# A change to a kernel

A Trainium2 kernel in raw Bass. Each change is traced through the code before it is run; then its result is given, and at the end why.

## The inputs

From the reference program:

~~~python
kernel_name = 'mk_gnn_resnorm_d4_gnn_r64_590b6a'
~~~

The reference program's inputs, by name, type and shape:

~~~text
x: float32 [50000, 256]
src: int32 [25000]
dst: int32 [25000]
edge_type_16: int32 [25000]
edge_type_24: int32 [25000]
edge_weight: float32 [25000]
L0_gnn_W: float32 [256, 512]
L0_gnn_gamma: float32 [256]
L0_gnn_beta: float32 [256]
L1_gnn_W1: float32 [16, 64, 4, 4]
L1_gnn_root1: float32 [256, 256]
L1_gnn_bias1: float32 [256]
L1_gnn_W2: float32 [16, 64, 4, 4]
L1_gnn_root2: float32 [256, 256]
L1_gnn_bias2: float32 [256]
L2_gnn_relation_emb: float32 [24, 256]
L2_gnn_fc_w: float32 [256, 512]
L2_gnn_fc_b: float32 [256]
L3_gnn_W1: float32 [256, 256]
L3_gnn_b1: float32 [256]
L3_gnn_W2: float32 [256, 256]
L3_gnn_b2: float32 [256]
~~~

## The kernel

This version passes the check below. Parts that the changes do not touch are left out, as marked.

~~~python
from contextlib import ExitStack
import numpy as np
import concourse.bass as bass
from concourse import mybir
F32 = mybir.dt.float32
BF16 = mybir.dt.bfloat16
F16 = mybir.dt.float16
I32 = mybir.dt.int32
ALU = mybir.AluOpType
ACT = mybir.ActivationFunctionType
AX = mybir.AxisListType
P = 128
# ... lines 13 to 15 left out
RING = 8
# ... lines 17 to 21 left out
ITEMS = ITEM_CHUNKS * P
R1, R2 = 16, 24
GROUP = 32
# ... lines 25 to 29 left out
LOAD, STORE, LAST = range(3)
# ... lines 31 to 36 left out
        self.groups = sb(f"{name}_groups", [1, 1], I32)
# ... lines 38 to 40 left out
def at(group, offset):
    return group * RING + offset, offset % RING, group + offset // RING
class Phase:
    def __init__(self, nc, name):
        self.nc, self.name, self.sems, self.ctx = nc, name, [], ExitStack()
    def __enter__(self):
        self.ctx.__enter__()
        return self
    def sem(self, name):
        s = self.ctx.enter_context(self.nc.semaphore(f"{self.name}_{name}"))
        self.sems.append(s)
        return s
    def pool_dma_sem(self, name):
        return self.nc.alloc_semaphore(f"{self.name}_{name}")
    def sb(self, name, shape, dt):
        return self.ctx.enter_context(self.nc.sbuf_tensor(f"{self.name}_{name}", shape, dt))
    def ps(self, name, shape, dt=F32):
        return self.ctx.enter_context(self.nc.psum_tensor(f"{self.name}_ps_{name}", shape, dt))
    def __exit__(self, *error):
        if error[0] is None:
            for s in self.sems:
                self.nc.gpsimd.sem_clear(s)
            self.nc.all_engine_barrier()
        return self.ctx.__exit__(*error)
def row_of(eng, graph, field, item):
# ... lines 66 to 110 stand in the diff
        pool.memset(gathered[:, slot, :], 0.0).then_inc(s["g_zeroed"], 1)
    pool.wait_ge(s["g_zeroed"], RING)
    if gathered.shape[2] > D:
        for slot in range(RING):
            pool.memset(gathered[:, slot, D:], 1.0).then_inc(s["g_zeroed"], 1)
        pool.wait_ge(s["g_zeroed"], 2 * RING)
    def gather(item, slot):
        pool.tensor_copy(index[:, slot, :], graph.meta[:, bass.ds(item, 1), OTHER].bitcast(I32))\
            .then_inc(s["index_copied"], 1)
        pool.wait_ge(s["index_copied"], item + 1)
        pool.sem_inc(s["passed"], 1)
        pool.indirect_dma_start(gathered[:, slot, 0:D], None, source[0:N_NODES, :],
                                bass.IndirectOffsetOnAxis(ap=index[:, slot, :], axis=0),
                                bounds_check=limit, oob_is_err=False).then_inc(s["in_g"][slot], 16)
    for k in range(RING):
        gather(k, k)
    groups = load_groups(pool, graph)
    with pool.Fori(0, groups) as g:
        for k in range(RING):
            item, slot, _ = at(g, k)
# ... lines 131 to 138 stand in the diff
    s["in_x"] = [ph.sem(f"in_x{k}") for k in range(RING)]
    s["in_g"] = [ph.pool_dma_sem(f"in_g{k}") for k in range(RING)]
    s["stored"] = [ph.sem(f"stored{k}") for k in range(RING)]
    if residual:
        s["in_res"] = [ph.sem(f"in_res{k}") for k in range(RING)]
        s["res_done"] = ph.sem("res_done")
    s["name"], s["x_done"], s["g_last"] = ph.name, x_done, g_done
    return s
class Chain:
    def __init__(self, eng, sem):
        self.eng, self.sem, self.count = eng, sem, 0
    def step(self, instruction):
        self.count += 1
        instruction.then_inc(self.sem, 1)
        self.eng.wait_ge(self.sem, self.count)
class Constants:
    def __init__(self, sb):
        self.iota16 = sb("iota16", [P, TILES + 1], F16)
        self.iota = sb("iota", [P, TILES + 1], F32)
        self.iota_kind = sb("iota_kind", [P, K3], F32)
        self.item_id = sb("item_id", [P, ITEM_CHUNKS], F32)
# ... lines 160 to 168 left out
        self.before = sb("before", [P, P], BF16)
        self.not_before = sb("not_before", [P, P], BF16)
def make_constants(nc, c):
    with Phase(nc, "const") as ph:
        made, numbered, spared = ph.sem("made"), ph.sem("numbered"), ph.sem("spared")
        with nc.Block() as block:
# ... lines 175 to 181 left out
            def _(pool):
# ... lines 183 to 190 left out
                pool.sem_inc(numbered, 1)
# ... lines 192 to 202 left out
def sort_edges(nc, c, arrays, graphs, item_records):
    src, dst, kind16, kind24, weight = arrays
    HALF = RING // 2
    with Phase(nc, "sort") as ph:
# ... lines 207 to 222 left out
        s_in, s_dve, s_keys = ph.sem("in"), ph.sem("dve"), ph.sem("keys")
        s_hot, s_hist, s_start = ph.sem("hot"), ph.sem("hist"), ph.sem("start")
        s_hot2, s_rank, s_read, s_empty = ph.sem("hot2"), ph.sem("rank"), ph.sem("read"), ph.sem("empty")
        s_int, s_split, s_placed = ph.sem("int"), ph.sem("split"), ph.sem("placed")
        s_staged, s_freed, s_passed, s_rec, s_pads = (ph.sem(n) for n in ("staged", "freed", "passed", "rec", "pads"))
# ... lines 228 to 231 left out
        with nc.Block() as block:
# ... lines 233 to 243 left out
            def _(dve):
# ... lines 245 to 259 left out
                def make(column, k, sem):
                    for o in range(2):
                        a = dve.snap(column + o * (EC + 1)) if not isinstance(column, int) else column + o * (EC + 1)
                        dve.tensor_scalar(onehot[0:EP, o, k, :], c.iota16[0:EP, :], flat(bucket)[:, bass.ds(a, 1)], None,
                                          ALU.is_equal).then_inc(sem, 1)
# ... lines 265 to 279 left out
                with dve.Fori(0, EC // RING) as g:
                    for half in range(2):
                        step = g * 2 + half
                        for q in range(HALF):
# ... lines 284 to 286 left out
                            for o in range(2):
                                a = dve.snap(column + o * (EC + 1))
                                dve.wait_ge(s_rank, column * 2 + (o + 1))
                                dve.scalar_tensor_tensor(junk[0:EP, o, :], c.iota[0:EP, :], flat(bucket)[:, bass.ds(a, 1)],
# ... lines 291 to 303 left out
            def _(act):
                act.wait_ge(s_rec, 1)
                with act.Fori(0, EC // RING) as g:
                    for half in range(2):
                        act.wait_ge(s_freed, g * 2 + half + 1)
                        act.sem_inc(s_passed, 1)
                        column = act.snap(g * RING + half * HALF)
                        act.copy(slot_rec[:, half], rec[:, :, bass.ds(column, HALF), :]).then_inc(s_staged, 1)
# ... lines 312 to 340 left out
            def _(pool):
# ... lines 342 to 345 left out
                pool.sem_inc(s_freed, 2)
                pool.wait_ge(s_pads, 32)
                pool.sem_inc(s_passed, 1)
                def scatter(step, half):
                    pool.wait_ge(s_staged, step + 1)
                    pool.sem_inc(s_passed, 1)
                    pool.wait_ge(s_placed, step + 1)
                    pool.sem_inc(s_passed, 1)
                    for q in range(HALF):
                        for o in range(2):
                            pool.indirect_dma_start(item_records[o][:],
                                                    bass.IndirectOffsetOnAxis(ap=place[:, half, o, q:q + 1], axis=0),
                                                    slot_rec[:, half, o, q, :], None).then_inc(s_out[half], 16)
                def free(half, lap):
                    pool.wait_ge(s_out[half], lap * out_per_half)
                    pool.sem_inc(s_freed, 1)
# ... lines 362 to 370 left out
def make_items(nc, c, graphs, item_records, item_rows):
    with Phase(nc, "items") as ph:
# ... lines 373 to 381 left out
        s_v, s_tab, s_out, s_in = ph.sem("v"), ph.sem("tab"), ph.sem("out"), ph.sem("in")
        KEEP = 3
        with nc.Block() as block:
            @block.vector
            def _(dve):
                chain = Chain(dve, s_v)
                for o in range(2):
                    b = graphs[o].buckets
                    n = TILES
                    for q in range(ITEM_CHUNKS):
                        item = c.item_id[:, q:q + 1]
                        chain.step(dve.tensor_scalar(junk[:, 0:n], b["end"][:, 0:n], item, 0.0, ALU.is_le, ALU.add,
# ... lines 394 to 401 left out
                    chain.step(dve.tensor_scalar(v[:, LOAD, :], tile_id[:, o, :], float(TILES - 1), float(P), ALU.min, ALU.mult))
# ... lines 403 to 405 left out
                    chain.step(dve.tensor_tensor(tmp2[:], v[:, LOAD, :], c.spare[:], ALU.subtract))
                    chain.step(dve.tensor_tensor(tmp2[:], tmp2[:], tmp[:], ALU.mult))
                    chain.step(dve.tensor_tensor(v[:, STORE, :], tmp2[:], c.spare[:], ALU.add))
# ... lines 409 to 431 left out
def pass_wait(eng, s, sem, value):
    eng.wait_ge(sem, value)
    eng.sem_inc(s["passed"], 1)
def one_hot(dve, c, graph, out, item, weight, sem):
    dve.tensor_scalar(out, c.iota[:, 0:P], graph.meta[:, bass.ds(item, 1), NODE],
                      weight, ALU.is_equal, ALU.mult).then_inc(sem, 1)
class Pair:
    def __init__(self, group, n):
        self.number = group * PAIRS + n
        self.item = group * RING + 2 * n
        self.slot = 2 * n % RING
        self.lap = group + n // PAIRS
        self.both = slice(self.slot, self.slot + 2)
    def each(self):
        return [(self.item + q, self.slot + q) for q in range(2)]
    def wait(self, eng, sem):
        eng.wait_ge(sem, self.number + 1)
    def wait_items(self, eng, sem):
        eng.wait_ge(sem, self.item + 2)
def run_pairs(eng, graph, steps):
    groups = load_groups(eng, graph)
    for n in range(-max(ahead for _, ahead in steps), 0):
        for step, ahead in steps:
            if n + ahead >= 0:
                step(Pair(0, n + ahead))
    with eng.Fori(0, groups) as g:
        for n in range(PAIRS):
            for step, ahead in steps:
                step(Pair(g, n + ahead))
class Norm:
    def __init__(self, ph, name, eps):
# ... lines 463 to 465 left out
        self.centred, self.squared, self.rooted, self.scaled, self.shifted = (
            ph.sem(f"{name}_{k}") for k in ("centred", "squared", "rooted", "scaled", "shifted"))
# ... lines 468 to 471 left out
    def spread(self, act, pair, values):
        pair.wait(act, self.centred)
        for _, k in pair.each():
            act.activation(self.junk[:, k % 2, :], values[:, k, :], ACT.Square, bias=self.minus_mean[:, k:k + 1],
                           accum_out=self.squares[:, k:k + 1]).then_inc(self.squared, 1)
        pair.wait_items(act, self.squared)
        act.activation(self.sd[:, pair.both], self.squares[:, pair.both], ACT.Sqrt, scale=1.0 / D, bias=self.eps[:])\
            .then_inc(self.rooted, 1)
    def invert(self, dve, pair):
        pair.wait(dve, self.rooted)
        dve.reciprocal(self.scale[:, pair.both], self.sd[:, pair.both]).then_inc(self.scaled, 1)
    def shift(self, dve, pair):
        pair.wait(dve, self.scaled)
        dve.tensor_tensor(self.bias[:, pair.both], self.minus_mean[:, pair.both], self.scale[:, pair.both], ALU.mult)\
            .then_inc(self.shifted, 1)
    def apply(self, act, s, pair, result, values):
        pass_wait(act, s, self.shifted, pair.number + 1)
        for _, k in pair.each():
            act.wait_ge(s["stored"][k], (pair.lap + 1) * 16)
            act.activation(result[:, k, :], values[:, k, :], ACT.Identity, scale=self.scale[:, k:k + 1],
                           bias=self.bias[:, k:k + 1]).then_inc(s["out_ready"], 1)
def mean_layer(nc, c, graph, w, gamma, beta, eps, x_in, x_out):
    with Phase(nc, "l0") as ph:
        x, gathered, agg_t, x_t, products, scaled, shifted, summed, result = (
            ph.sb(k, [P, RING, D], F32) for k in ("x", "gathered", "agg_t", "x_t", "products", "scaled", "shifted",
                                                  "summed", "result"))
        index = ph.sb("index", [P, RING, 1], I32)
        hot = ph.sb("hot", [P, RING, P], F32)
        ps_a = [ph.ps(f"a{k}", [P, 2 * D])[:, 0:D] for k in range(2)]
        ps_x = [ph.ps(f"x{k}", [P, 2 * D])[:, 0:D] for k in range(2)]
        ps_b = [ph.ps(f"b{k}", [P, 2 * D])[:, 0:D] for k in range(4)]
        s = ring_sems(ph, "summed")
        for k in ("g_done", "made", "a_done", "acc", "xt", "b_done", "products", "scaled", "shifted", "summed"):
            s[k] = ph.sem(k)
        inner, outer = Norm(ph, "inner", eps), Norm(ph, "outer", eps)
# ... lines 507 to 523 stand in the diff
                                                 graph.keep[:, bass.ds(j, 1)], ps_a[k % 2], ALU.mult, ALU.add)\
                            .then_inc(s["acc"], 1)
                        one_hot(dve, c, graph, hot[:, (k + 2) % RING, :], j + 2, graph.meta[:, bass.ds(j + 2, 1), WEIGHT],
                                s["made"])
                def centre_inner(pair):
# ... lines 529 to 535 stand in the diff
                    pair.wait(dve, inner.scaled)
                    for j, k in pair.each():
                        dve.wait_ge(s["scaled"], j + 1)
                        dve.scalar_tensor_tensor(shifted[:, k, :], scaled[:, k, :], inner.scale[:, k:k + 1], beta[:],
                                                 ALU.mult, ALU.add).then_inc(s["shifted"], 1)
                    for j, k in pair.each():
                        dve.wait_ge(s["shifted"], j + 1)
                        dve.scalar_tensor_tensor(summed[:, k, :], shifted[:, k, :], 0.0, x[:, k, :], ALU.max, ALU.add,
                                                 accum_out=outer.sum[:, k:k + 1]).then_inc(s["summed"], 1)
                def centre_outer(pair):
                    pair.wait_items(dve, s["summed"])
                    outer.centre(dve, pair)
                dve.memset(agg_t[:], 0.0).then_inc(s["zeroed"], 1)
                dve.memset(result[:], 0.0).then_inc(s["zeroed"], 1)
# ... lines 550 to 558 stand in the diff
                    for j, k in pair.each():
                        act.wait_ge(s["a_done"], j + 1)
                        act.copy(x_t[:, k, :], ps_x[k % 2]).then_inc(s["xt"], 1)
                def take(pair):
                    for j, k in pair.each():
# ... lines 564 to 572 stand in the diff
                    for j, k in pair.each():
                        pe.wait_ge(s["in_g"][k], (pair.lap + 1) * 16)
                        pe.wait_ge(s["made"], j + 1)
                        for f in range(2):
                            last = pe.matmul(ps_a[k % 2][:, f * P:(f + 1) * P], gathered[:, k, f * P:(f + 1) * P],
                                             hot[:, k, :], start=True, stop=True)
                        last.then_inc(s["g_done"], 1)
                        pe.wait_ge(s["in_x"][k], (pair.lap + 1) * 16)
                        for f in range(2):
                            last = pe.transpose(ps_x[k % 2][:, f * P:(f + 1) * P], x[:, k, f * P:(f + 1) * P], c.ident[:])
                        last.then_inc(s["a_done"], 1)
                def product(pair):
                    for j, k in pair.each():
                        pe.wait_ge(s["acc"], j + 2)
                        pe.wait_ge(s["xt"], j + 1)
                        for i in range(4):
                            left = agg_t if i < 2 else x_t
# ... lines 590 to 596 stand in the diff
        self.mv = ph.sb(f"{name}_mv", [P, 2, 2], F32)
        self.sd = ph.sb(f"{name}_sd", [P, 2], F32)
        self.rs = ph.sb(f"{name}_rs", [P, 2], F32)
        self.st, self.ag, self.dev, self.inv = (ph.sem(f"{name}_{k}") for k in ("st", "ag", "dev", "inv"))
    def moments(self, dve, s, values, j, p):
        dve.bn_stats(self.stats[:, p, :], values).then_inc(self.st, 1)
        pass_wait(dve, s, self.st, j + 1)
        dve.bn_aggr(self.mv[:, p, :], self.stats[:, p, :]).then_inc(self.ag, 1)
    def deviation(self, act, eps, j, p):
        act.wait_ge(self.ag, j + 1)
        act.activation(self.sd[:, p:p + 1], self.mv[:, p, 1:2], ACT.Sqrt, bias=eps[:]).then_inc(self.dev, 1)
    def inverse(self, dve, j, p):
        dve.wait_ge(self.dev, j + 1)
        dve.reciprocal(self.rs[:, p:p + 1], self.sd[:, p:p + 1]).then_inc(self.inv, 1)
    def apply(self, dve, out, values, p):
        return dve.tensor_scalar(out, values, self.mv[:, p, 0:1], self.rs[:, p:p + 1], ALU.subtract, ALU.mult)
def count_edges(nc, c, graph, node_rows):
    HALF = RING // 2
    with Phase(nc, "count") as ph:
        hot = ph.sb("hot", [P, RING, P], BF16)
        kind = ph.sb("kind", [P, RING, R1], BF16)
# ... lines 618 to 620 left out
        row = ph.sb("row", [P, 2, RING, P], F16)
# ... lines 622 to 627 left out
        s = {k: ph.sem(k) for k in ("made", "counted", "taken", "zeroed", "passed", "turned", "named", "named_out",
                                    "summed", "hot_t", "kind2", "looked", "own", "shared", "chain", "last")}
        row_in = [ph.sem(f"row{h}") for h in range(2)]
        with nc.Block() as block:
            @block.sync
            def _(sp):
# ... lines 634 to 637 left out
                for h in range(2):
                    sp.dma_start(row[:, h], node_rows[h * RING:(h + 1) * RING, :].partition_broadcast(P))\
                        .then_inc(row_in[h], 16)
                with sp.Fori(0, (groups + 1) // 2) as pair:
                    for h in range(2):
                        first = sp.snap((pair + 1) * 2 * RING + h * RING, min_val=0, max_val=ITEMS - RING)
                        sp.wait_ge(s["hot_t"], pair * 2 + (h + 1))
                        sp.dma_start(row[:, h], node_rows[bass.ds(first, RING), :].partition_broadcast(P))\
                            .then_inc(row_in[h], 16)
                for h in range(2):
                    sp.wait_ge(row_in[h], ((groups + 1) // 2 + 1) * 16)
                    sp.sem_inc(s["passed"], 1)
            @block.vector
            def _(dve):
                def kinds(out, item, n):
                    return dve.tensor_tensor(out, graph.meta[:, bass.ds(item, n), KIND].unsqueeze(2).broadcast_to([P, n, R1]),
                                             c.iota[:, 0:R1].unsqueeze(1).broadcast_to([P, n, R1]), ALU.is_equal)
                def make(item, half):
                    for q in range(HALF):
                        dve.tensor_scalar(hot[:, half * HALF + q, :], c.iota16[:, 0:P],
                                          graph.meta[:, bass.ds(item + q, 1), NODE], None, ALU.is_equal)
                    kinds(kind[:, half * HALF:(half + 1) * HALF, :], item, HALF).then_inc(s["made"], 1)
# ... lines 660 to 669 left out
                dve.sem_inc(s["passed"], 1)
# ... lines 671 to 673 left out
                last.then_inc(s["summed"], 1)
                def look(j, g, h, lap):
                    dve.wait_ge(row_in[h], (lap + 1) * 16)
                    dve.sem_inc(s["passed"], 1)
                    dve.tensor_scalar(hot_t[:, h], row[:, h], c.item_id[:, 0:1], None, ALU.is_equal).then_inc(s["hot_t"], 1)
                    kinds(kind2[:, h], j, RING).then_inc(s["kind2"], 1)
                def take(j, g, h):
# ... lines 681 to 684 left out
                    dve.tensor_reduce(graph.share[:, bass.ds(j, RING)], own[:, h], AX.X, ALU.add).then_inc(s["shared"], 1)
                look(0, 0, 0, 0)
                dve.wait_ge(s["kind2"], 1)
                with dve.Fori(0, (groups + 1) // 2) as pair:
                    for h in range(2):
                        g = pair * 2 + h
                        look((g + 1) * RING, g + 1, 1 - h, pair + h)
                        take(g * RING, g, h)
# ... lines 693 to 699 left out
            def _(act):
# ... lines 701 to 705 left out
                act.sem_inc(s["taken"], 2)
                with act.Fori(0, groups) as g:
                    for half in range(2):
                        pass_wait(act, s, s["counted"], g * 2 + half + 1)
                        act.copy(window[:, :, bass.ds(g * RING + half * HALF, HALF)],
                                 ps_c[half].rearrange("p (k r) -> p r k", r=R1)).then_inc(s["taken"], 1)
            @block.tensor
            def _(pe):
# ... lines 714 to 728 left out
                pe.wait_ge(s["summed"], 1)
                with pe.Fori(0, (groups + 1) // 2) as pair:
                    for h in range(2):
                        g = pair * 2 + h
                        pe.load(regs, graph.table[0:1, LAST, bass.ds(g * RING, RING)])
                        pass_wait(pe, s, s["hot_t"], g + 1)
                        for k in range(RING):
                            item = pe.snap(regs[k], min_val=0, max_val=ITEMS - 1)
                            last = pe.matmul(ps_e[h][:, k * R1:(k + 1) * R1], hot_t[:, h, k, :],
                                             total[:, :, bass.ds(item, 1)].rearrange("p r k -> p (r k)"), start=True, stop=True)
                        last.then_inc(s["looked"], 1)
def relation_layer(nc, c, graph, name, root, table, bias, eps, x_in, x_out, residual=None):
    with Phase(nc, name) as ph:
        x = ph.sb("x", [P, RING, D], F32)
        res = None if residual is None else ph.sb("res", [P, RING, D], F32)
        gathered = ph.sb("gathered", [P, RING, D], F32)
        index = ph.sb("index", [P, RING, 1], I32)
# ... lines 746 to 754 left out
        summed = ph.sb("summed", [P, 2, D], F32)
        result = ph.sb("result", [P, RING, D], F32)
# ... lines 757 to 760 left out
        s = ring_sems(ph, "a_done", "multiplied", residual is not None)
        for k in ("made_kind", "made_hot", "a_done", "xt", "kt", "w_done", "multiplied", "message", "b_done", "total",
                  "biased"):
            s[k] = ph.sem(k)
        norm = OldNorm(ph, s, "norm") if residual is not None else None
        with nc.Block() as block:
            @block.sync
            def _(sp):
                move_tiles(sp, graph, s, x, x_in, result, x_out, None if residual is None else (res, residual))
            @block.gpsimd
            def _(pool):
                gather_rows(pool, graph, s, index, gathered, x_in)
            @block.vector
            def _(dve):
                def make_kind(j, k, lap):
                    dve.tensor_scalar(first[:, k:k + 1], graph.keep[:, bass.ds(j, 1)], -1.0, 1.0, ALU.mult, ALU.add)
                    dve.tensor_scalar(kind[:, k, :], c.iota_kind[:], graph.meta[:, bass.ds(j, 1), KIND], None,
                                      ALU.is_equal).then_inc(s["made_kind"], 1)
                def make_hot(j, k, lap):
                    one_hot(dve, c, graph, hot[:, k % 2, :], j, graph.share[:, bass.ds(j, 1)], s["made_hot"])
                def multiply(j, k, lap):
                    dve.wait_ge(s["in_g"][k], (lap + 1) * 16)
                    dve.wait_ge(s["w_done"], j + 1)
                    rows = gathered[:, k, :].rearrange("p (b i) -> p i b", i=4).unsqueeze(3).broadcast_to([P, 4, 64, 4])
                    dve.tensor_tensor(part[:].rearrange("p i (b o) -> p i b o", o=4), rows,
# ... lines 786 to 790 left out
                def finish(j, k, lap):
                    p = k % 2
                    dve.wait_ge(s["b_done"], j + 1)
                    dve.scalar_tensor_tensor(total[:, p, :], total[:, 1 - p, :], graph.keep[:, bass.ds(j, 1)],
# ... lines 795 to 798 left out
                    if residual is not None:
                        dve.wait_ge(s["in_res"][k], (lap + 1) * 16)
                        dve.wait_ge(s["biased"], j + 1)
                        dve.tensor_tensor(summed[:, p, :], biased[:, k % 4, :], res[:, k, :], ALU.add)\
                            .then_inc(s["res_done"], 1)
                        dve.wait_ge(s["res_done"], j + 1)
                        norm.moments(dve, s, summed[:, p, :], j, p)
                def normalise(j, k, lap):
                    norm.inverse(dve, j, k % 2)
                    dve.wait_ge(s["stored"][k], (lap + 1) * 16)
                    dve.wait_ge(norm.inv, j + 1)
                    norm.apply(dve, result[:, k, :], summed[:, k % 2, :], k % 2).then_inc(s["out_ready"], 1)
                dve.memset(total[:], 0.0).then_inc(s["zeroed"], 1)
                dve.memset(result[:], 0.0).then_inc(s["zeroed"], 1)
# ... lines 813 to 821 left out
                with dve.Fori(0, groups) as g:
                    for k in range(RING):
                        multiply(*at(g, k + 2))
                        finish(*at(g, k + 1))
                        if residual is not None:
# ... lines 827 to 829 left out
            def _(act):
                def evacuate(j, k, lap):
# ... lines 832 to 836 left out
                evacuate(*at(0, 0))
                evacuate(*at(0, 1))
                evacuate(*at(0, 2))
                if residual is not None:
                    norm.deviation(act, eps, 0, 0)
                with act.Fori(0, groups) as g:
                    for k in range(RING):
                        j = g * RING + k
                        evacuate(*at(g, k + 3))
                        if residual is not None:
                            norm.deviation(act, eps, j + 1, (k + 1) % 2)
                        else:
                            act.wait_ge(s["stored"][k], (g + 1) * 16)
                            act.wait_ge(s["biased"], j + 1)
                            act.activation(result[:, k, :], biased[:, k % 4, :], ACT.Relu).then_inc(s["out_ready"], 1)
            @block.tensor
            def _(pe):
                def turn(j, k, lap):
                    pe.wait_ge(s["made_kind"], j + 1)
                    pe.transpose(ps_k[0:K3, 0:P], kind[:, k, :], c.ident_b[:])
                    pe.wait_ge(s["in_x"][k], (lap + 1) * 16)
# ... lines 858 to 868 left out
                def products(j, k, lap):
# ... lines 870 to 881 left out
                products(*at(0, 0))
                blocks(*at(0, 1))
                turn(*at(0, 2))
                with pe.Fori(0, groups) as g:
                    for k in range(RING):
                        products(*at(g, k + 1))
                        blocks(*at(g, k + 2))
                        turn(*at(g, k + 3))
def at_plus(j, k, lap, more):
    return j + more, (k + more) % RING, lap + (k + more) // RING
def interaction_layer(nc, c, graph, w1, w2, bias, eps, x_in, x_out):
    with Phase(nc, "l3") as ph:
        x = ph.sb("x", [P, RING, D], F32)
        gathered = ph.sb("gathered", [P, RING, D], F32)
        index = ph.sb("index", [P, RING, 1], I32)
# ... lines 897 to 904 left out
        summed = ph.sb("summed", [P, 2, D], F32)
        result = ph.sb("result", [P, RING, D], F32)
# ... lines 907 to 909 left out
        s = ring_sems(ph, "summed")
        for k in ("made", "a_done", "g_done", "acc", "xt", "mix", "b_done", "biased", "leaky", "squared", "rooted",
                  "guarded", "inverted", "summed"):
            s[k] = ph.sem(k)
        norm = OldNorm(ph, s, "norm")
        with nc.Block() as block:
            @block.sync
            def _(sp):
                move_tiles(sp, graph, s, x, x_in, result, x_out)
            @block.gpsimd
            def _(pool):
                gather_rows(pool, graph, s, index, gathered, x_in)
            @block.vector
            def _(dve):
                def make(j, k, lap):
                    one_hot(dve, c, graph, hot[:, k % 2, :], j, graph.meta[:, bass.ds(j, 1), WEIGHT], s["made"])
                def accumulate(j, k, lap):
                    p = k % 2
                    dve.wait_ge(s["a_done"], j + 1)
                    dve.scalar_tensor_tensor(agg_t[:, p, :], agg_t[:, 1 - p, :], graph.keep[:, bass.ds(j, 1)], ps_a[p],
                                             ALU.mult, ALU.add).then_inc(s["acc"], 1)
                    make(*at_plus(j, k, lap, 2))
                    dve.wait_ge(s["xt"], j + 1)
                    dve.wait_ge(s["acc"], j + 1)
                    dve.scalar_tensor_tensor(mix_t[:, p, :], x_t[:, p, :], 1.0, agg_t[:, p, :], ALU.add, ALU.mult)\
                        .then_inc(s["mix"], 1)
# ... lines 936 to 942 left out
                def add(j, k, lap):
# ... lines 944 to 950 left out
                    dve.scalar_tensor_tensor(summed[:, p, :], leaky[:, p, :], length[:, 2, p:p + 1], x[:, k, :],
                                             ALU.mult, ALU.add).then_inc(s["summed"], 1)
                    dve.wait_ge(s["summed"], j + 1)
                    norm.moments(dve, s, summed[:, p, :], j, p)
                def normalise(j, k, lap):
                    norm.inverse(dve, j, k % 2)
                    dve.wait_ge(s["stored"][k], (lap + 1) * 16)
                    dve.wait_ge(norm.inv, j + 1)
                    norm.apply(dve, result[:, k, :], summed[:, k % 2, :], k % 2).then_inc(s["out_ready"], 1)
                dve.memset(agg_t[:], 0.0).then_inc(s["zeroed"], 1)
                dve.memset(result[:], 0.0).then_inc(s["zeroed"], 1)
# ... lines 962 to 965 left out
                accumulate(*at(0, 0))
                accumulate(*at(0, 1))
                activate(*at(0, 0))
                accumulate(*at(0, 2))
                activate(*at(0, 1))
                add(*at(0, 0))
                with dve.Fori(0, groups) as g:
                    for k in range(RING):
                        accumulate(*at(g, k + 3))
# ... lines 975 to 978 left out
            def _(act):
                def evacuate(j, k, lap):
# ... lines 981 to 990 left out
                evacuate(*at(0, 0))
                evacuate(*at(0, 1))
                measure(*at(0, 0))
                evacuate(*at(0, 2))
                measure(*at(0, 1))
                norm.deviation(act, eps, 0, 0)
                with act.Fori(0, groups) as g:
                    for k in range(RING):
                        evacuate(*at(g, k + 3))
# ... lines 1000 to 1002 left out
            def _(pe):
                def gather_sum(j, k, lap):
                    pe.wait_ge(s["in_g"][k], (lap + 1) * 16)
                    pe.wait_ge(s["made"], j + 1)
                    for f in range(2):
                        last = pe.matmul(ps_a[k % 2][:, f * P:(f + 1) * P], gathered[:, k, f * P:(f + 1) * P],
                                         hot[:, k % 2, :], start=True, stop=True)
                    last.then_inc(s["g_done"], 1)
                    pe.wait_ge(s["in_x"][k], (lap + 1) * 16)
# ... lines 1012 to 1014 left out
                def product(j, k, lap):
# ... lines 1016 to 1025 left out
                gather_sum(*at(0, 0))
                gather_sum(*at(0, 1))
                product(*at(0, 0))
                gather_sum(*at(0, 2))
                product(*at(0, 1))
                with pe.Fori(0, groups) as g:
                    for k in range(RING):
                        gather_sum(*at(g, k + 3))
                        product(*at(g, k + 2))
# ... lines 1035 to 1038 left out
class InverseRoot:
    def __init__(self, ph, name):
# ... lines 1041 to 1046 left out
        self.have_v, self.logged, self.first, self.s_a, self.s_b, self.done = (
            ph.sem(f"{name}_{k}") for k in ("have_v", "logged", "first", "s_a", "s_b", "done"))
    def guess(self, act, shift, j, p):
# ... lines 1050 to 1052 left out
        act.activation(self.y[:, p:p + 1], self.log[:, p:p + 1], ACT.Exp, scale=-0.5, bias=shift[:])\
# ... lines 1054 to 1062 left out
def attention_hop(nc, c, graph, name, head_w, tail_w, shift, x_in, x_out, residual=None):
    last_hop = residual is not None
    with Phase(nc, name) as ph:
        x = ph.sb("x", [P, RING, D], F32)
        res = ph.sb("res", [P, RING, D], F32) if last_hop else None
        gathered = ph.sb("gathered", [P, RING, D + 1], F32)
        index = ph.sb("index", [P, RING, 1], I32)
# ... lines 1070 to 1090 left out
        summed = ph.sb("summed", [P, 2, D], F32) if last_hop else None
        result = ph.sb("result", [P, RING, D], F32)
# ... lines 1093 to 1101 left out
        for k in ("made", "turned", "kt", "xt", "hw_done", "ht", "tail", "diag", "e_done", "fifth", "minus", "mx", "lk",
                  "old", "mm", "expo", "t_done", "expo_t", "agg_done", "c1", "c2", "den", "agg", "dmax", "rden", "y",
                  "squared"):
            s[k] = ph.sem(k)
        inv = InverseRoot(ph, "inv")
        if last_hop:
            s["summed"] = ph.sem("summed")
            norm, inv2 = OldNorm(ph, s, "norm"), InverseRoot(ph, "inv2")
        with nc.Block() as block:
            @block.sync
            def _(sp):
                move_tiles(sp, graph, s, x, x_in, result, x_out, (res, residual) if last_hop else None)
            @block.gpsimd
            def _(pool):
                gather_rows(pool, graph, s, index, gathered, x_in)
            @block.vector
            def _(dve):
                def make(j, k, lap):
                    dve.tensor_scalar(kind[:, k, :], c.iota[:, 0:GROUP], graph.meta[:, bass.ds(j, 1), KIND], None,
                                      ALU.is_equal)
                    dve.tensor_scalar(mask[:, k, :], c.iota[:, 0:P], graph.meta[:, bass.ds(j, 1), NODE], MASK,
                                      ALU.not_equal, ALU.mult).then_inc(s["made"], 1)
                def score(j, k, lap):
                    p = k % 2
                    dve.wait_ge(s["hw_done"], j + 1)
                    dve.tensor_tensor_reduce(out=junk[:], in0=gathered[:, k, :], in1=ps_w[:, 0:D + 1], scale=1.0,
# ... lines 1128 to 1131 left out
                def maximum(j, k, lap):
# ... lines 1133 to 1135 left out
                    dve.scalar_tensor_tensor(old, minus_max[:, 1 - p:2 - p], graph.keep[:, bass.ds(j, 1)],
                                             restart[:, bass.ds(j, 1)], ALU.mult, ALU.add).then_inc(s["old"], 1)
# ... lines 1138 to 1148 left out
                def combine(j, k, lap):
# ... lines 1150 to 1153 left out
                    dve.tensor_scalar(scale_old[:, q], corr, graph.keep[:, bass.ds(j, 1)], None, ALU.mult)\
# ... lines 1155 to 1173 left out
                def scale_rows(j, k, lap):
                    p = k % 2
                    inv.refine(dve, j, p)
                    if not last_hop:
                        dve.wait_ge(s["stored"][k], (lap + 1) * 16)
                        dve.wait_ge(inv.done, j + 1)
                        dve.tensor_scalar(result[:, k, :], y[:, p, :], inv.root[:, p:p + 1], None, ALU.mult)\
                            .then_inc(s["out_ready"], 1)
                        return
                    dve.wait_ge(s["in_res"][k], (lap + 1) * 16)
                    dve.wait_ge(inv.done, j + 1)
                    dve.scalar_tensor_tensor(summed[:, p, :], y[:, p, :], inv.root[:, p:p + 1], res[:, k, :],
                                             ALU.mult, ALU.add).then_inc(s["res_done"], 1)
                    dve.wait_ge(s["res_done"], j + 1)
                    norm.moments(dve, s, summed[:, p, :], j, p)
                    dve.wait_ge(norm.ag, j + 1)
                    dve.tensor_scalar(inv2.v[:, p:p + 1], norm.mv[:, p, 1:2], EPS, None, ALU.add).then_inc(inv2.have_v, 1)
                def normalise(j, k, lap):
                    p = k % 2
                    inv2.refine(dve, j, p)
                    dve.wait_ge(s["stored"][k], (lap + 1) * 16)
                    dve.wait_ge(inv2.done, j + 1)
                    dve.tensor_scalar(result[:, k, :], summed[:, p, :], norm.mv[:, p, 0:1], inv2.root[:, p:p + 1],
# ... lines 1197 to 1203 left out
                dve.memset(result[:], 0.0).then_inc(s["zeroed"], 1)
# ... lines 1205 to 1208 left out
                for n in range(-5, 0):
                    for step, ahead in ((maximum, 4), (score, 5), (combine, 2), (scale_rows, 1), (transposed, 3)):
                        if n + ahead >= 0:
                            step(*at(0, n + ahead))
                with dve.Fori(0, groups) as g:
                    for k in range(RING):
                        maximum(*at(g, k + 4))
                        score(*at(g, k + 5))
                        combine(*at(g, k + 2))
# ... lines 1218 to 1223 left out
            def _(act):
# ... lines 1225 to 1230 left out
                def evacuate(j, k, lap):
# ... lines 1232 to 1240 left out
                def measure(j, k, lap):
# ... lines 1242 to 1244 left out
                    inv.guess(act, shift, j, k % 2)
                def outer(j, k, lap):
                    inv2.guess(act, shift, j, k % 2)
                steps = [(leak, 4), (heads, 5), (evacuate, 6), (exponentials, 4), (measure, 2)]
                if last_hop:
                    steps.append((outer, 1))
                act.preload_act_table_set("natural_log_exp_and_others")
                groups = load_groups(act, graph)
                for n in range(-6, 0):
                    for step, ahead in steps:
                        if n + ahead >= 0:
                            step(*at(0, n + ahead))
                with act.Fori(0, groups) as g:
                    for k in range(RING):
                        for step, ahead in steps:
                            step(*at(g, k + ahead))
            @block.tensor
            def _(pe):
                def turn(j, k, lap):
                    pe.wait_ge(s["made"], j + 1)
                    pe.transpose(ps_k[0:GROUP, 0:P], kind[:, k, :], c.ident[:])
                    pe.wait_ge(s["in_x"][k], (lap + 1) * 16)
# ... lines 1267 to 1269 left out
                def project(j, k, lap):
                    p = k % 2
                    pe.wait_ge(s["kt"], j + 1)
                    pe.wait_ge(s["in_g"][k], (lap + 1) * 16)
# ... lines 1274 to 1290 left out
                def aggregate(j, k, lap):
# ... lines 1292 to 1294 left out
                    pe.matmul(ps_g[:, 0:D], expo_t[:, k % 2, :], gathered[:, k, 0:D], start=True, stop=True)\
# ... lines 1296 to 1298 left out
                for n in range(-6, 0):
                    for step, ahead in steps:
                        if n + ahead >= 0:
                            step(*at(0, n + ahead))
                with pe.Fori(0, groups) as g:
                    for k in range(RING):
                        for step, ahead in steps:
                            step(*at(g, k + ahead))
class Weights:
    def __init__(self, sb):
# ... lines 1309 to 1318 left out
        self.shift = sb("shift", [P, 1], F32)
def load_weights(nc, c, w, a):
    with Phase(nc, "weights") as ph:
# ... lines 1322 to 1329 left out
        s_in, s_zero, s_v, s_fc = ph.sem("in"), ph.sem("zero"), ph.sem("v"), ph.sem("fc")
        with nc.Block() as block:
# ... lines 1332 to 1361 left out
            def _(dve):
# ... lines 1363 to 1366 left out
                dve.memset(w.shift[:], float(np.log(2.0) * LN_SCALE / 2))
                dve.wait_ge(s_in, 20 * 16)
                for k in range(2):
                    source = full[k]
                    for part in range(3):
                        rows = slice(part * GROUP, (part + 1) * GROUP)
                        chain.step(dve.tensor_copy(piece[k][:], source[:]))
                        chain.step(dve.tensor_copy(w.table[k][rows, :], piece[k][rows, :]))
                        chain.step(dve.tensor_tensor(rest[k][:], source[:], piece[k][:], ALU.subtract))
                        source = rest[k]
# ... lines 1377 to 1391 left out
def build(nc, a, out):
    def dram(name, shape, dt=F32):
        return nc.dram_tensor(name, shape, dt).ap()
    with ExitStack() as ctx:
# ... lines 1396 to 1404 left out
        with ExitStack() as prep:
            def sb_prep(name, shape, dt):
                return prep.enter_context(nc.sbuf_tensor(name, shape, dt))
            for g, n in zip(graphs, ("src", "dst")):
# ... lines 1409 to 1417 left out
        relation_layer(nc, c, by_dst, "l1b", w.root[1], w.table[1], w.bias[1], w.eps, h, x2, residual=x1)
        attention_hop(nc, c, by_src, "l2a", w.head, w.tail, w.shift, x2, z)
        attention_hop(nc, c, by_src, "l2b", w.head, w.tail, w.shift, z, x3, residual=x2)
# ... lines 1421 to 1442 left out
~~~

## The check

Each version is built for the chip and then run in the instruction-level simulator with its race detector on. The run must end, and the outputs must be finite and agree with the reference within bounds. A version can fail by a data race, a semaphore race, a deadlock, NaN or inf, wrong values, a read of memory that it has not written, or a refusal by the build. The simulator fills memory that was never written with NaN and refuses most reads of bytes that still belong to an earlier tile.

## Change 1, to the kernel above

~~~diff
--- before.py
+++ after.py
@@ -66,45 +66,46 @@
     return eng.value_load(graph.table[0:1, field, bass.ds(item, 1)], min_val=0, max_val=ALL_ROWS - P)
 def load_groups(eng, graph):
     return eng.value_load(graph.groups[0:1, 0:1], min_val=1, max_val=-(-MAX_ITEMS // RING))
-def move_tiles(sp, graph, s, tiles, source, result, target, residual=None):
+def move_tiles(sp, graph, s, tiles, source, result, target, residual=None, lead=0):
     load_regs, store_regs = ([sp.alloc_register(f"{s['name']}_{n}{k}") for k in range(RING)] for n in ("load", "store"))
     def rows_of(regs, field, first_item):
         sp.load(regs, graph.table[0:1, field, bass.ds(first_item, RING)])
         return [sp.snap(r, min_val=0, max_val=ALL_ROWS - P) for r in regs]
-    first_rows = rows_of(load_regs, LOAD, 0)
-    def load(item, slot):
-        row = first_rows[item]
+    def load(row, slot, used=None):
+        if used is not None:
+            sp.wait_ge(s[s["x_done"]], used)
         sp.dma_start(tiles[:, slot, :], source[bass.ds(row, P), :]).then_inc(s["in_x"][slot], 16)
         if residual is not None:
+            if used is not None:
+                sp.wait_ge(s["res_done"], used)
             sp.dma_start(residual[0][:, slot, :], residual[1][bass.ds(row, P), :]).then_inc(s["in_res"][slot], 16)
     sp.wait_ge(s["zeroed"], 2)
     for slot in range(RING):
         sp.dma_start(target[ROWS + slot * P:ROWS + (slot + 1) * P, :], result[:, slot, :]).then_inc(s["stored"][slot], 16)
+    rows = rows_of(load_regs, LOAD, 0)
     for k in range(RING):
-        load(k, k)
+        load(rows[k], k)
     groups = load_groups(sp, graph)
+    rows = rows_of(load_regs, LOAD, RING)
+    for k in range(lead):
+        load(rows[k], k, k + 1)
     with sp.Fori(0, groups) as g:
-        rows, next_rows = rows_of(store_regs, STORE, g * RING), rows_of(load_regs, LOAD, (g + 1) * RING)
+        rows, next_rows = rows_of(store_regs, STORE, g * RING), rows_of(load_regs, LOAD, (g + 1) * RING + lead)
         for k in range(RING):
-            item, slot, _ = at(g, k)
-            row, nrow = rows[k], next_rows[k]
+            item = g * RING + k
+            if lead:
+                load(next_rows[k], (k + lead) % RING, item + (lead + 1))
             sp.wait_ge(s["out_ready"], item + 1)
-            sp.dma_start(target[bass.ds(row, P), :], result[:, slot, :]).then_inc(s["stored"][slot], 16)
-            sp.wait_ge(s[s["x_done"]], item + 1)
-            sp.dma_start(tiles[:, slot, :], source[bass.ds(nrow, P), :]).then_inc(s["in_x"][slot], 16)
-            if residual is not None:
-                sp.wait_ge(s["res_done"], item + 1)
-                sp.dma_start(residual[0][:, slot, :], residual[1][bass.ds(nrow, P), :])\
-                    .then_inc(s["in_res"][slot], 16)
+            sp.dma_start(target[bass.ds(rows[k], P), :], result[:, k, :]).then_inc(s["stored"][k], 16)
+            if not lead:
+                load(next_rows[k], k, item + 1)
     for slot in range(RING):
         sp.wait_ge(s["stored"][slot], (groups + 1) * 16)
         sp.sem_inc(s["passed"], 1)
-        sp.wait_ge(s["in_x"][slot], (groups + 1) * 16)
-        sp.sem_inc(s["passed"], 1)
-        if residual is not None:
-            sp.wait_ge(s["in_res"][slot], (groups + 1) * 16)
+        for sem in (s["in_x"][slot],) if residual is None else (s["in_x"][slot], s["in_res"][slot]):
+            sp.wait_ge(sem, (groups + 1 + (slot < lead)) * 16)
             sp.sem_inc(s["passed"], 1)
-def gather_rows(pool, graph, s, index, gathered, source):
+def gather_rows(pool, graph, s, index, gathered, source, extra=0):
     limit = pool.alloc_register(f"limit_{s['name']}")
     pool.reg_mov(limit, N_NODES - 1)
     for slot in range(RING):
@@ -131,8 +132,12 @@
             pool.wait_ge(s[s["g_last"]], item + 1)
             pool.sem_inc(s["passed"], 1)
             gather(item + RING, slot)
+    for slot in range(extra):
+        pool.wait_ge(s[s["g_last"]], groups * RING + slot + 1)
+        pool.sem_inc(s["passed"], 1)
+        gather((groups + 1) * RING + slot, slot)
     for slot in range(RING):
-        pool.wait_ge(s["in_g"][slot], (groups + 1) * 16)
+        pool.wait_ge(s["in_g"][slot], (groups + 1 + (slot < extra)) * 16)
         pool.sem_inc(s["passed"], 1)
 def ring_sems(ph, x_done, g_done="g_done", residual=False):
     s = {k: ph.sem(k) for k in ("zeroed", "out_ready", "passed", "g_zeroed", "index_copied")}
@@ -507,17 +512,17 @@
         with nc.Block() as block:
             @block.sync
             def _(sp):
-                move_tiles(sp, graph, s, x, x_in, result, x_out)
+                move_tiles(sp, graph, s, x, x_in, result, x_out, lead=4)
             @block.gpsimd
             def _(pool):
-                gather_rows(pool, graph, s, index, gathered, x_in)
+                gather_rows(pool, graph, s, index, gathered, x_in, extra=2)
             @block.vector
             def _(dve):
                 def make(pair):
                     for j, k in pair.each():
                         one_hot(dve, c, graph, hot[:, k, :], j, graph.meta[:, bass.ds(j, 1), WEIGHT], s["made"])
-                def accumulate(pair, ahead=None):
-                    for (j, k), more in zip(pair.each(), ahead.each() if ahead else (None, None)):
+                def accumulate(pair):
+                    for j, k in pair.each():
                         pass_wait(dve, s, s["a_done"], j + 1)
                         dve.wait_ge(s["acc"], j + 1)
                         dve.scalar_tensor_tensor(agg_t[:, k, :], agg_t[:, (k - 1) % RING, :],
@@ -529,7 +534,6 @@
                     pair.wait_items(dve, s["products"])
                     inner.centre(dve, pair)
                 def combine(pair):
-                    inner.invert(dve, pair)
                     for j, k in pair.each():
                         dve.scalar_tensor_tensor(scaled[:, k, :], products[:, k, :], inner.minus_mean[:, k:k + 1],
                                                  gamma[:], ALU.add, ALU.mult).then_inc(s["scaled"], 1)
@@ -550,9 +554,9 @@
                 dve.wait_ge(s["zeroed"], 2)
                 dve.sem_inc(s["acc"], 1)
                 make(Pair(0, 0))
-                run_pairs(dve, graph, ((lambda p: outer.invert(dve, p), 0), (centre_inner, 1),
-                                       (lambda p: outer.shift(dve, p), 0), (accumulate, 3),
-                                       (combine, 1), (centre_outer, 1)))
+                run_pairs(dve, graph, ((lambda p: outer.invert(dve, p), 0), (centre_outer, 1),
+                                       (lambda p: inner.invert(dve, p), 2), (lambda p: outer.shift(dve, p), 0),
+                                       (centre_inner, 3), (accumulate, 5), (combine, 2)))
             @block.scalar
             def _(act):
                 def evacuate(pair):
@@ -564,9 +568,9 @@
                         act.wait_ge(s["b_done"], j + 1)
                         act.activation(products[:, k, :], ps_b[k % 4], ACT.Identity, accum_out=inner.sum[:, k:k + 1])\
                             .then_inc(s["products"], 1)
-                run_pairs(act, graph, ((lambda p: outer.apply(act, s, p, result, summed), 0), (evacuate, 3),
-                                       (lambda p: inner.spread(act, p, products), 1), (take, 2),
-                                       (lambda p: outer.spread(act, p, summed), 1)))
+                run_pairs(act, graph, ((lambda p: outer.spread(act, p, summed), 1),
+                                       (lambda p: inner.spread(act, p, products), 3),
+                                       (lambda p: outer.apply(act, s, p, result, summed), 0), (take, 4), (evacuate, 5)))
             @block.tensor
             def _(pe):
                 def gather_sum(pair):
@@ -590,7 +594,7 @@
                             last = pe.matmul(ps_b[k % 4], left[:, k, i % 2 * P:(i % 2 + 1) * P], w[:, i, :],
                                              start=(i == 0), stop=(i == 3))
                         last.then_inc(s["b_done"], 1)
-                run_pairs(pe, graph, ((product, 2), (gather_sum, 3)))
+                run_pairs(pe, graph, ((product, 4), (gather_sum, 5)))
 class OldNorm:
     def __init__(self, ph, s, name):
         self.stats = ph.sb(f"{name}_stats", [P, 2, 6], F32)
~~~

### Trace

1. The diff, in order.
 - `move_tiles`: gains `lead=0`. `load` takes a row and an optional `used` count. `lead` extra loads precede the loop, and in-loop loads shift by `lead`. Final waits become `groups + 1 + (slot < lead)`. Touches `in_x`, `in_res`, `stored`, `x_done`.
 - `gather_rows`: `extra=0`, extra gathers after the loop, final `in_g` counts.
 - l0: `lead=4`, `extra=2`. `accumulate` loses `ahead`. `inner.invert` leaves `combine` and becomes its own step.
 - DVE order: outer.invert 0, centre_outer 1, inner.invert 2, outer.shift 0, centre_inner 3, accumulate 5, combine 2.
 - ACT order: outer.spread 1, inner.spread 3, outer.apply 0, take 4, evacuate 5. PE: product 4, gather_sum 5.

2. Other layers, lead 0. `if not lead: load(next_rows[k], k, item + 1)` stores first, then waits `x_done`, loads, waits `res_done`, loads. That is the old order. The new `rows_of(load_regs, LOAD, RING)` only reads the table; the eight first loads were issued earlier in SP's program. In the loop `rows` is rebound to the STORE rows before use. Unchanged in effect.

3. Load counts with lead 4, G groups. The first 8 loads are items 0..7. The lead loads are items 8..11 in slots 0..3. The loop loads item i+12 in slot (k+4)%8, last 8G+11. Slots 0..3 receive G+2 loads and slots 4..7 G+1, matching `(groups + 1 + (slot < lead)) * 16`. PE's last pair is 4G-1+5 = 4G+4, items 8G+8 and 8G+9, in slots 0 and 1 at lap G+1, needing (G+2)*16. Supplied.

4. Gather counts. The loop ends at item 8G+7; the extras are 8G+8 and 8G+9, slots 0 and 1. Each waits `g_done` >= 8G+slot+1, which PE reaches. `index_copied` needs item+1, and the items are contiguous, so the value is exact. `in_g[0]` and `in_g[1]` total G+2 increments of 16. Equal to the final wait.

5. Is an x slot overwritten too early? Item i+12 replaces item i+4, and the wait is `summed` >= i+5. For i=0: slot 4, item 4, `summed` >= 5. That instruction is the last reader on DVE; PE's transpose of the same item precedes its `a_done`, `acc`, `b_done` and products. The lead loads wait k+1 for item k. Safe.

6. Prologue deadlock? DVE: n=-5 acc(0); -4 acc(1); -3 centre_inner(0), acc(2); -2 inner.invert(0), centre_inner(1), acc(3), combine(0); -1 centre_outer(0), inner.invert(1), centre_inner(2), acc(4), combine(1). acc(4) needs items 8 and 9 in x, whose loads need `summed` 1 and 2, from combine(0) at n=-2. centre_inner(0) needs take(0), ACT n=-4, from product(0), PE n=-4, from acc(0). inner.invert(0) needs inner.spread(0), ACT n=-3. Every need points backwards.

7. First loop trip. acc(5) needs items 10 and 11; their loads need `summed` 3 and 4, from combine(1). SP at item 0 waits `summed` >= 5, from combine(2) at n=0 after acc(5). `out_ready` 1 comes from apply(0), which needs shift(0), placed before acc(5) on DVE. Proceeds.

8. Middle trip n. acc(n+5) needs items 2n+10 and 2n+11, loaded by SP at i=2n-2 and 2n-1. The second sits behind the store wait `out_ready` >= 2n-1, from apply(n-1). That needs shift(n-1) on DVE trip n-1 and, ahead of it on ACT, outer.spread(n) and inner.spread(n+2). Their centres, centre_outer(n) and centre_inner(n+2), are in DVE trip n-1, before acc(n+4). acc(n+4) in turn uses loads from an earlier SP trip. No cycle.

9. Tail. SP's last load waits `summed` >= 8G+4; the last combine is pair 4G+1, items up to 8G+3, giving exactly 8G+4. Last take and product are both pair 4G+3; inner centre, spread both 4G+2; outer centre, spread both 4G. These pair off.

10. PSUM reuse. gather_sum(m) follows product(m-1), which waits `acc` j+2 (one initial increment) and `xt` j+1 for pair m-1, so `ps_a` and `ps_x` are free. product(m) writes the `ps_b` banks of pair m-2. PE holds `xt` of pair m, from evacuate(m) in ACT trip m-5, while take(m-2) is in trip m-6; ACT is strict FIFO by the Trainium skill's TensorE page. Ordered.

11. Ring reuse at distance four pairs.
 - `agg_t`, `x_t`: writers wait `a_done` of pair m, issued after product(m-1), hence after product(m-4).
 - `hot`: slot (k+2)%8 held item j-6, consumed before `a_done` j+1.
 - `products`: take(m) needs acc(m), DVE trip m-5; combine(m-4) is in trip m-6, and the `rooted` wait of inner.invert(m-4) in that trip covers spread(m-4).
 - `summed`: combine(m) in DVE trip m-2 could overtake apply(m-4). In the same trip outer.invert(m-2) waits `rooted` from outer.spread(m-2), ACT trip m-3, after apply(m-4) in trip m-4. This closes it.
 - outer `scale`, `bias`: pair m is written after `rooted`(m), ACT trip m-1, later than apply(m-4).
 - outer `sd`: outer.spread(m) waits centred(m), which DVE issues after invert(m-1).

12. The moved `inner.invert`: does `combine` still see `minus_mean` and `scale`? The instruction reading `minus_mean` no longer has an invert directly before it. inner.invert(m) is earlier in the same DVE trip and waits `rooted`(m), set after ACT waited for centred(m). `scale` is covered by `pair.wait(dve, inner.scaled)`, value m+1. The VectorE page warns that a same-engine read after write needs a semaphore; both have one.

13. Bounds. `meta` is now read up to j+2 = 8G+11, `table` up to 8G+11, `keep` up to 8G+9. In `count_edges`, an odd G makes `look((g + 1) * RING...)` read `meta` to 8G+15, and `max_val=ITEMS - RING` is declared for row 8G+16. This suggests room, but the array widths, the constants and the filling of padding records are left out. The extra items never reach a store, so their values do not reach an output.

14. Semaphore races. A slot's next `in_x` increment follows `summed` of the prior item, hence PE's wait. Extra gathers follow `g_done`, hence the `in_g` wait. All final DMA counts are waited for before the phase clears semaphores.

15. Weighing. No fault was found. The riskiest new access is combine(m) writing `summed` over pair m-4 while ACT may still apply it; the `rooted` wait in `outer.invert` closes that. Residual doubt lies in the unseen array widths and in `centre`. The forecast is a pass.

Verdict before the run: it passes the check (chance of passing: 85 in 100).

### Result

The version passed the check.

## Why change 1 passed

A near version deadlocked:

~~~text
DeadlockException: Deadlock detected!
simulate(): machine quiescent with 11 timeline(s) still parked — deadlock:
  Core 0: SP waits for ACT, ACT waits for PE, PE waits for SP.
  The program has branches, so an instruction said to be still to come may never run.
  Core 0: SP is stuck at I-11484 (FusedRegOps, just before kernel.py:92): l0_out_ready (Sem150) is 0 and must be >= 1. ACT I-3039 (Activation, kernel.py:498) would add 1, but comes 17 instructions after I-3000, where ACT is stuck; 7 more instructions would add to it.
[cut]
~~~

From that version to this one:

~~~diff
--- before.py
+++ after.py
@@ -67,44 +67,42 @@
 def load_groups(eng, graph):
     return eng.value_load(graph.groups[0:1, 0:1], min_val=1, max_val=-(-MAX_ITEMS // RING))
-def move_tiles(sp, graph, s, tiles, source, result, target, residual=None, extra=0):
+def move_tiles(sp, graph, s, tiles, source, result, target, residual=None, lead=0):
     load_regs, store_regs = ([sp.alloc_register(f"{s['name']}_{n}{k}") for k in range(RING)] for n in ("load", "store"))
     def rows_of(regs, field, first_item):
         sp.load(regs, graph.table[0:1, field, bass.ds(first_item, RING)])
         return [sp.snap(r, min_val=0, max_val=ALL_ROWS - P) for r in regs]
-    first_rows = rows_of(load_regs, LOAD, 0)
-    def load(item, slot):
-        row = first_rows[item]
+    def load(row, slot, used=None):
+        if used is not None:
+            sp.wait_ge(s[s["x_done"]], used)
         sp.dma_start(tiles[:, slot, :], source[bass.ds(row, P), :]).then_inc(s["in_x"][slot], 16)
         if residual is not None:
+            if used is not None:
+                sp.wait_ge(s["res_done"], used)
             sp.dma_start(residual[0][:, slot, :], residual[1][bass.ds(row, P), :]).then_inc(s["in_res"][slot], 16)
     sp.wait_ge(s["zeroed"], 2)
     for slot in range(RING):
         sp.dma_start(target[ROWS + slot * P:ROWS + (slot + 1) * P, :], result[:, slot, :]).then_inc(s["stored"][slot], 16)
+    rows = rows_of(load_regs, LOAD, 0)
     for k in range(RING):
-        load(k, k)
+        load(rows[k], k)
     groups = load_groups(sp, graph)
+    rows = rows_of(load_regs, LOAD, RING)
+    for k in range(lead):
+        load(rows[k], k, k + 1)
     with sp.Fori(0, groups) as g:
-        rows, next_rows = rows_of(store_regs, STORE, g * RING), rows_of(load_regs, LOAD, (g + 1) * RING)
+        rows, next_rows = rows_of(store_regs, STORE, g * RING), rows_of(load_regs, LOAD, (g + 1) * RING + lead)
         for k in range(RING):
-            item, slot, _ = at(g, k)
-            row, nrow = rows[k], next_rows[k]
+            item = g * RING + k
+            if lead:
+                load(next_rows[k], (k + lead) % RING, item + (lead + 1))
             sp.wait_ge(s["out_ready"], item + 1)
-            sp.dma_start(target[bass.ds(row, P), :], result[:, slot, :]).then_inc(s["stored"][slot], 16)
-            sp.wait_ge(s[s["x_done"]], item + 1)
-            sp.dma_start(tiles[:, slot, :], source[bass.ds(nrow, P), :]).then_inc(s["in_x"][slot], 16)
-            if residual is not None:
-                sp.wait_ge(s["res_done"], item + 1)
-                sp.dma_start(residual[0][:, slot, :], residual[1][bass.ds(nrow, P), :])\
-                    .then_inc(s["in_res"][slot], 16)
-    for slot in range(extra):
-        sp.wait_ge(s[s["x_done"]], groups * RING + slot + 1)
-        sp.dma_start(tiles[:, slot, :], source[slot * P:(slot + 1) * P, :]).then_inc(s["in_x"][slot], 16)
+            sp.dma_start(target[bass.ds(rows[k], P), :], result[:, k, :]).then_inc(s["stored"][k], 16)
+            if not lead:
+                load(next_rows[k], k, item + 1)
     for slot in range(RING):
         sp.wait_ge(s["stored"][slot], (groups + 1) * 16)
         sp.sem_inc(s["passed"], 1)
-        sp.wait_ge(s["in_x"][slot], (groups + 1 + (slot < extra)) * 16)
-        sp.sem_inc(s["passed"], 1)
-        if residual is not None:
-            sp.wait_ge(s["in_res"][slot], (groups + 1) * 16)
+        for sem in (s["in_x"][slot],) if residual is None else (s["in_x"][slot], s["in_res"][slot]):
+            sp.wait_ge(sem, (groups + 1 + (slot < lead)) * 16)
             sp.sem_inc(s["passed"], 1)
 def gather_rows(pool, graph, s, index, gathered, source, extra=0):
@@ -515,5 +513,5 @@
             @block.sync
             def _(sp):
-                move_tiles(sp, graph, s, x, x_in, result, x_out, extra=2)
+                move_tiles(sp, graph, s, x, x_in, result, x_out, lead=4)
             @block.gpsimd
             def _(pool):
~~~

The weak place is SP's order of loads and stores once `(accumulate, 5)` and `(gather_sum, 5)` run five pairs ahead.

Before the loop PE reaches pair 4, items 8 and 9, and waits for `in_x[0]` at 32.

In the near version item 8 was loaded only inside the loop, after `sp.wait_ge(s["out_ready"], item + 1)` for item 0. The message shows SP there, with `l0_out_ready` 0 and needed 1. The add comes from ACT's `outer.apply`, 17 instructions after I-3000. Likely ACT sat in `evacuate` of pair 4, on `a_done` 9, which PE withholds until item 8 is in `x`. That closes SP, ACT, PE. Its `extra` loads came after the loop, so they could not help.

Here `load(rows[k], k, k + 1)` issues items 8 to 11 before the loop, waiting only for `summed` 1 to 4. `combine(0)` and `combine(1)` supply those at n=-2 and n=-1.

Inside the loop the load of item i+12 stands before the store of item i. At i=0 it waits for `summed` 5 from `combine(2)`, whose preceding `accumulate` of pair 5 needs items 10 and 11, already requested.

The deciding rule comes from the code: an engine's program is in order, so a load behind a wait cannot feed that wait.

The trace in hindsight. The forecast was right. Steps 6 to 8 decided it: they follow the lead loads, the first `out_ready` wait and a middle trip, and find every need met by earlier work. Step 8 names only the `out_ready` wait; the load at i=2n-1 also waits for `summed` 2n+4, which `combine(n+1)` gives in DVE trip n-1, so its conclusion holds.



Step 13 rested on left-out array widths and padding records, and step 15 kept a doubt about `centre`. The pass settles both for the simulated inputs; other inputs and the chip are not run.

To carry over. When a software pipeline is made to run further ahead than its ring of loads, compare the furthest item needed before the first store with the last load issued ahead of that store's wait. Then repeat the count for a middle trip, including the waits attached to the early loads.
